# A change to a kernel

A Trainium2 kernel in raw Bass. Each change is traced through the code before it is run; then its result is given, and at the end why.

## The inputs

The reference program's inputs, by name, type and shape:

~~~text
x: float32 [128, 32, 512]
cond_128: float32 [128, 128]
fside_S_0: float32 [32]
L0_cond_weight: float32 [32, 8, 9]
L0_cond_c_weight: float32 [32, 128]
L0_ffn_base_W: float32 [512, 512]
L0_ffn_base_b: float32 [512]
L0_ffn_router_W: float32 [15, 512]
L0_ffn_router_b: float32 [15]
L0_ffn_A: float32 [8, 16, 512]
L0_ffn_B: float32 [8, 512, 16]
L0_ffn_expert_map: int32 [15]
~~~

## The kernel

This version passes the check below. Parts that the changes do not touch are left out, as marked.

~~~python
from contextlib import ExitStack
import concourse.bass as bass
from concourse import mybir
F32 = mybir.dt.float32
BF16 = mybir.dt.bfloat16
F32R = mybir.dt.float32r
I32 = mybir.dt.int32
ALU = mybir.AluOpType
ACT = mybir.ActivationFunctionType
AX_X = mybir.AxisListType.X
P = 128
N, C, L = 128, 32, 512
TAPS, GROUPS, PAD = 9, 4, 4
E, R = 8, 16
ROUTES = 2 * E - 1
TOP = E
LORA_SCALE = 32.0 / 16.0
LOWEST = -3.0e38
Q = P // C
TILES = N // Q
HALVES = 2
CH = C // HALVES
PAIR = 2 * Q
BP = P // CH
M = L // BP
MI = M + 1
BLOCKS = 2
RUNS = BP // 2
HR = E * R
FRONT = HR + ROUTES + 1
WIDE = FRONT + L
BANK = 512
HALF = L // 2
XRING = 4
UNROLL = 4
WARM_UP, WARM_BETWEEN, WARM_END = 9, 7, 5
def build(nc, x_blocks, x_rows, conv_w, cond, wide_w, up_w, biases, expert_map, out):
    ctx = ExitStack()
    with ctx:
        def sb(name, shape, dt=F32):
            return ctx.enter_context(nc.sbuf_tensor(name, shape, dt))
        def pb(name, shape):
            return ctx.enter_context(nc.psum_tensor(name, shape, F32))
        def sem(name):
            return ctx.enter_context(nc.semaphore(name))
        conv_sb = sb("conv_sb", [P, HALVES, BLOCKS, P])
        conv_hi = sb("conv_hi", [P, HALVES, BLOCKS, P], F32R)
        conv_lo = sb("conv_lo", [P, HALVES, BLOCKS, P], F32R)
        cond_in_sb = sb("cond_in_sb", [P, N + HALVES * P + HALVES])
        cond_t_sb = cond_in_sb[:, 0:N]
        cond_w_sb = cond_in_sb[:, N:N + HALVES * P].rearrange("p (h q) -> p h q", h=HALVES)
        conv_b_sb = cond_in_sb[:, N + HALVES * P:]
        cond_sb = sb("cond_sb", [P, HALVES, N])
# ... lines 54 to 65 left out
        ident = sb("ident", [P, P])
        zeros = sb("zeros", [P, L], BF16)
        zero_exp = sb("zero_exp", [P, 1])
        x_in = [sb(f"x_in{i}", [P, HALVES, PAIR, MI]) for i in range(2)]
        x_hi = [sb(f"x_hi{i}", [P, HALVES, PAIR, MI], F32R) for i in range(2)]
        x_lo = [sb(f"x_lo{i}", [P, HALVES, PAIR, MI], F32R) for i in range(2)]
        y_rows = [sb(f"y_rows{i}", [P, HALVES, PAIR, M]) for i in range(2)]
        xr = [sb(f"xr{i}", [P, L]) for i in range(XRING)]
        y = [sb(f"y{i}", [P, RUNS, P]) for i in range(2)]
# ... lines 75 to 88 left out
        hw = [sb(f"hw{i}", [P, E * R]) for i in range(2)]
        hw_hi = [sb(f"hw_hi{i}", [P, P], F32R) for i in range(2)]
        hw_lo = [sb(f"hw_lo{i}", [P, P], F32R) for i in range(2)]
        conv_ps = pb("conv_ps", [P, HALVES, PAIR, M])
        turn_ps = pb("turn_ps", [P, Q // 2, HALVES, BP, CH])
        hwt_ps = pb("hwt_ps", [P, BANK])
        wide_ps = [pb(f"wide_ps{i}", [P, 2, BANK]) for i in range(2)]
        first_ps = wide_ps[0][:, :, 0:Q * M].rearrange("p h (n m) -> p h n m", m=M)
        spare_ps = conv_ps[:, :, :, :].rearrange("p h n m -> p h (n m)")
        cond_ps = hwt_ps[:, 0:HALVES * N].rearrange("p (h n) -> p h n", h=HALVES)
        conv_w_in = sem("conv_w_in")
        cond_in = sem("cond_in")
# ... lines 101 to 104 left out
        zeros_ready = sem("zeros_ready")
        conv_hi_ready = sem("conv_hi_ready")
        conv_lo_ready = sem("conv_lo_ready")
        x_first_in = sem("x_first_in")
        x_hi_first = sem("x_hi_first")
        x_lo_first = sem("x_lo_first")
        y_rows_first = sem("y_rows_first")
        cond_summed = sem("cond_summed")
# ... lines 113 to 117 left out
        map_ready = sem("map_ready")
        ident_zeroed = sem("ident_zeroed")
        ident_ready = sem("ident_ready")
        x_loaded = [sem(f"x_loaded{i}") for i in range(2)]
        xr_loaded = [sem(f"xr_loaded{i}") for i in range(XRING)]
        stored = [sem(f"stored{i}") for i in range(XRING)]
        x_hi_ready = sem("x_hi_ready")
        x_lo_ready = sem("x_lo_ready")
        conv_done = sem("conv_done")
        y_rows_ready = sem("y_rows_ready")
        turned = sem("turned")
# ... lines 129 to 139 left out
        rest_ready = sem("rest_ready")
        chosen_ready = sem("chosen_ready")
# ... lines 142 to 151 left out
        def each_step(eng, step):
            for t in range(UNROLL):
                step(t, t % UNROLL, t // 2)
            with eng.Fori(1, TILES // UNROLL - 2) as group:
                for k in range(UNROLL):
                    step(group * UNROLL + k, k, group * (UNROLL // 2) + k // 2)
            for t in range(TILES - 2 * UNROLL, TILES + 1):
                step(t, t % UNROLL, t // 2)
        def from_tile(t, least):
            return not isinstance(t, int) or t >= least
        def up_to_tile(t, most):
            return not isinstance(t, int) or t <= most
        def copy_turned(copy, t, k, j, ready):
            for low in range(2):
                src = turn_ps[j * M:(j + 1) * M, :, :, low * RUNS:(low + 1) * RUNS, :]
                dst = y[k % 2][low * M:(low + 1) * M, :, j * (P // 2):(j + 1) * (P // 2)]
                copy(dst.rearrange("m r (a o) -> m a r o", o=CH),
                     src.rearrange("m a h r o -> m (a h) r o")).then_inc(ready, 1)
        def split_wide(eng, ops, runs):
            for r in runs:
                eng.wait_ge(wide_hi_ready, r + 1)
                ops.tensor_tensor(wide_lo[:, r, :], wide_sb[:, r, :],
                                  wide_hi[:, r, :].bitcast(F32), ALU.subtract)\
                    .then_inc(wide_lo_ready, 1)
        def sums_of(t, k):
            if isinstance(t, int) and t >= TILES - 2:
                return spare_ps if t == TILES - 2 else wide_ps[0][:, :, :]
            return wide_ps[k % 2][:, :, :]
        def hwt_of(t):
            if isinstance(t, int) and t == TILES - 1:
                return turn_ps[:, 0, 0, :, :].rearrange("p r o -> p (r o)")
            return hwt_ps[:, 0:P]
        def linear_sums(t, k):
            flat = sums_of(t, k).rearrange("p b n -> p (b n)")
            return flat[:, FRONT:FRONT + 2 * (BANK - FRONT)]\
                .rearrange("p (b n) -> p b n", b=2)[:, :, 0:HALF]
        block = ctx.enter_context(nc.Block())
        @block.sync
        def _(sync):
            sync.dma_start(x_in[0][:, :, 0:Q, :], x_blocks[0, :, :, 0:Q, :])\
                .then_inc(x_first_in, 16)
            sync.dma_start(conv_sb[:, :, :, :], conv_w).then_inc(conv_w_in, 16)
            sync.dma_start(cond_in_sb[:, :], cond).then_inc(cond_in, 16)
            sync.dma_start(x_in[0][:, :, Q:, :], x_blocks[0, :, :, Q:, :]).then_inc(x_loaded[0], 16)
            for r in range(0, RUNS, 2):
                sync.dma_start(wide_sb[:, r:r + 2, :], wide_w[:, r:r + 2, :])\
                    .then_inc(wide_in[r // 2], 16)
            sync.dma_start(x_in[1][:, :, :, :], x_blocks[1]).then_inc(x_loaded[1], 16)
            sync.dma_start(up_sb[:, :], up_w).then_inc(up_in, 16)
            sync.dma_start(xr[0][:, :], x_rows[0]).then_inc(xr_loaded[0], 16)
            sync.dma_start(xr[1][:, :], x_rows[1]).then_inc(xr_loaded[1], 16)
            sync.wait_ge(x_lo_first, 2)
            sync.dma_start(x_in[0][:, :, :, :], x_blocks[2]).then_inc(x_loaded[0], 16)
            sync.wait_ge(x_lo_first, 2 + HALVES)
            sync.dma_start(x_in[1][:, :, :, :], x_blocks[3]).then_inc(x_loaded[1], 16)
            def step(t, k, p):
                if k % 2 == 0 and up_to_tile(t, TILES - 10):
                    sync.wait_ge(x_lo_ready, p + 1)
                    sync.dma_start(x_in[k // 2][:, :, :, :], x_blocks[p + 4])\
                        .then_inc(x_loaded[k // 2], 16)
                if from_tile(t, 2):
                    sync.wait_ge(out_added, t - 1)
                    sync.dma_start(out[t - 2], xr[(k - 2) % XRING][:, :])\
                        .then_inc(stored[(k - 2) % XRING], 16)
                if from_tile(t, 1) and up_to_tile(t, TILES - 2):
                    i = (k + 1) % XRING
                    if from_tile(t, 3):
                        sync.wait_ge(stored[i], (t - 3 - i) * 4 + 16)
                    sync.dma_start(xr[i][:, :], x_rows[t + 1]).then_inc(xr_loaded[i], 16)
            each_step(sync, step)
            last = (TILES - 1) % XRING
            for b in range(2):
                columns = slice(b * HALF, (b + 1) * HALF)
                sync.wait_ge(out_added, TILES + b)
                sync.dma_start(out[TILES - 1, :, columns], xr[last][:, columns])\
                    .then_inc(stored[last], 16)
            for i in range(XRING):
                sync.wait_ge(stored[i], 16 * (TILES // XRING + (1 if i == last else 0)))
        @block.scalar
        def _(act):
            act.wait_ge(zeros_ready, 1)
            nc.scalar.activation(zero_exp[:, :], zeros[:, 0:1], ACT.Exp)
            act.wait_ge(conv_w_in, 16)
            for h in range(HALVES):
                nc.scalar.activation(conv_hi[:, h, :, :], conv_sb[:, h, :, :], ACT.Copy)\
                    .then_inc(conv_hi_ready, 1)
            act.wait_ge(x_loaded[0], 16)
            nc.scalar.activation(x_hi[0][:, :, Q:, :], x_in[0][:, :, Q:, :], ACT.Copy)\
                .then_inc(x_hi_ready, 1)
            def wide_high(runs):
                for r in runs:
                    act.wait_ge(wide_in[r // 2], 16)
                    nc.scalar.activation(wide_hi[:, r, :], wide_sb[:, r, :], ACT.Copy)\
                        .then_inc(wide_hi_ready, 1)
            def exponentials(t, k):
                act.wait_ge(shifted_ready, t + 1)
                nc.scalar.activation(exps[k % 2][:, :], shifted[k % 2][:, :], ACT.Exp,
                                     accum_out=total[k % 2][:, :]).then_inc(exps_ready, 1)
            def x_high(p, j):
                act.wait_ge(x_loaded[j], (p - j) * 8 + 16)
                act.wait_ge(conv_done, 2 * p - 2)
                nc.scalar.activation(x_hi[j][:, :, :, :], x_in[j][:, :, :, :], ACT.Copy)\
                    .then_inc(x_hi_ready, 1)
            def y_odd(t, k):
                if from_tile(t, 2):
                    act.wait_ge(y_lo_ready, t - 1)
                act.wait_ge(turned, t + 1)
                copy_turned(nc.scalar.copy, t, k, 1, y_odd_ready)
            def y_high(t, k):
                act.wait_ge(y_even_ready, 2 * t + 2)
                act.wait_ge(y_odd_ready, 2 * t + 2)
                if from_tile(t, 2):
                    act.wait_ge(linear_done, t - 1)
                nc.scalar.activation(y_hi[k % 2][:, :, :], y[k % 2][:, :, :], ACT.Copy)\
                    .then_inc(y_hi_ready, 1)
            def hw_high(t, k):
                if from_tile(t, 2):
                    act.wait_ge(out_done, t - 1)
                act.wait_ge(hwt_done, t + 1)
                nc.scalar.activation(hw_hi[k % 2][:, :], hwt_of(t), ACT.Copy)\
                    .then_inc(hw_hi_ready, 1)
            wide_high(range(RUNS // 2))
            y_odd(0, 0)
            y_high(0, 0)
            wide_high(range(RUNS // 2, RUNS))
            act.wait_ge(x_loaded[1], 16)
            nc.scalar.activation(x_hi[1][:, :, :, :], x_in[1][:, :, :, :], ACT.Copy)\
                .then_inc(x_hi_ready, 1)
            def step(t, k, p):
                if isinstance(t, int) and t == 0:
                    act.wait_ge(up_in, 16)
                    nc.scalar.activation(up_hi[:, :], up_sb[:, :], ACT.Copy,
                                         scale=LORA_SCALE).then_inc(up_hi_ready, 1)
                    y_odd(1, 1)
                    y_high(1, 1)
                    x_high(2, 0)
                elif isinstance(t, int) and t == TILES - 2:
                    exponentials(t - 1, k - 1)
                    y_odd(t + 1, k + 1)
                    y_high(t + 1, k + 1)
                    hw_high(t - 1, k - 1)
                elif isinstance(t, int) and t > TILES - 2:
                    exponentials(t - 1, k - 1)
                    if t == TILES:
                        hw_high(t - 2, k - 2)
                        hw_high(t - 1, k - 1)
                else:
                    exponentials(t - 1, k - 1)
                    if k % 2 == 0 and up_to_tile(t, TILES - 6):
                        x_high(p + 2, k // 2)
                    y_odd(t + 1, k + 1)
                    hw_high(t - 1, k - 1)
                    y_high(t + 1, k + 1)
            each_step(act, step)
        @block.gpsimd
        def _(pool):
            nc.gpsimd.memset(zeros[:, :], 0.0).then_inc(zeros_ready, 1)
            nc.gpsimd.memset(ident[:, :], 0.0).then_inc(ident_zeroed, 1)
            pool.wait_ge(ident_zeroed, 1)
            nc.gpsimd.affine_select(out=ident[:, :], in_=ident[:, :], compare_op=ALU.not_equal,
                                    fill=1.0, base=0, pattern=[[-1, P]], channel_multiplier=1)\
                .then_inc(ident_ready, 1)
            pool.dma_start(map_i[:, :], expert_map.partition_broadcast(P)).then_inc(map_in, 16)
            split_wide(pool, nc.gpsimd, range(1))
            pool.dma_start(biases_sb[:, :], biases.partition_broadcast(P)).then_inc(biases_in, 16)
            def bias_rows(t, k):
                pool.wait_ge(xr_loaded[k], (t - k) * 4 + 16)
                nc.gpsimd.tensor_tensor(xr[k][:, :], xr[k][:, :], base_b_sb[:, :], ALU.add)\
                    .then_inc(xr_biased, 1)
            def x_low(p, i):
                pool.wait_ge(x_hi_ready, p + 1)
                nc.gpsimd.tensor_tensor(x_lo[i][:, :, :, :], x_in[i][:, :, :, :],
                                        x_hi[i][:, :, :, :].bitcast(F32), ALU.subtract)\
                    .then_inc(x_lo_ready, 1)
            def y_low(t, k):
                pool.wait_ge(y_hi_ready, t + 1)
                nc.gpsimd.tensor_tensor(y_lo[k % 2][:, :, :], y[k % 2][:, :, :],
                                        y_hi[k % 2][:, :, :].bitcast(F32), ALU.subtract)\
                    .then_inc(y_lo_ready, 1)
            y_low(0, 0)
            pool.wait_ge(biases_in, 16)
            def step(t, k, p):
                if isinstance(t, int) and t in (0, TILES - 2):
                    y_low(t + 1, k + 1)
                    if t == 0:
                        x_low(p + 2, 0)
                    bias_rows(t, k)
                    return
                if k % 2 == 0 and up_to_tile(t, TILES - 6):
                    x_low(p + 2, k // 2)
                if up_to_tile(t, TILES - 2):
                    bias_rows(t, k)
                    y_low(t + 1, k + 1)
            each_step(pool, step)
            bias_rows(TILES - 1, (TILES - 1) % XRING)
        @block.tensor
        def _(pe):
            def keep_warm(bank, count):
                for n in range(count):
                    nc.tensor.matmul(bank, zeros[:, 0:P], zeros[:, :], start=True, stop=True)
            def conv(sums, i, h, first, last):
                n = 0
                for w, a in ((conv_hi, x_hi), (conv_lo, x_hi), (conv_hi, x_lo)):
                    for b in range(BLOCKS):
                        mm = nc.tensor.matmul(sums, w[:, h, b, :],
                                              a[i][:, h, first:last, b:b + M], start=n == 0,
                                              stop=n == 3 * BLOCKS - 1)
                        n += 1
                return mm
            def conv_half(t, k, p):
                pe.wait_ge(y_rows_ready, t + 1)
                if from_tile(t, 2):
                    pe.wait_ge(x_lo_ready, p)
                else:
                    pe.wait_ge(x_lo_first, t + 3)
                conv(conv_ps[:, k % 2, :, :], (k // 2 + 1) % 2, k % 2, 0, PAIR).then_inc(conv_done, 1)
            def turn(t, k):
                i = (k // 2) % 2
                if from_tile(t, 1):
                    pe.wait_ge(y_rows_ready, t + 2 - k % 2)
                    pe.wait_ge(y_even_ready, 2 * t)
                    pe.wait_ge(y_odd_ready, 2 * t)
                else:
                    pe.wait_ge(y_rows_first, HALVES)
                for a in range(Q // 2):
                    for h in range(HALVES):
                        first = Q * (k % 2) + 2 * a
                        mm = nc.tensor.transpose(
                            turn_ps[:, a, h, :, :].rearrange("p r o -> p (r o)"),
                            y_rows[i][:, h, first:first + 2, :].rearrange("p n m -> p (n m)"),
                            ident[:, :])
                mm.then_inc(turned, 1)
            FRONT_BANK, NEXT_BANK = 0, 1
            HIGH, W_REST, Y_REST = (y_hi, wide_hi), (y_hi, wide_lo), (y_lo, wide_hi)
# ... lines 386 to 469 left out
            def step(t, k, p):
                if isinstance(t, int) and t == 0:
                    return first_step()
                if not up_to_tile(t, TILES - 3):
                    return last_steps(t) if t == TILES - 2 else None
                conv_half(t, k, p)
                if from_tile(t, 2):
                    pe.wait_ge(out_added, t - 1)
                pe.wait_ge(y_lo_ready, t + 1)
                linear(t, k, range(RUNS // 2))
                turn(t + 1, k + 1)
                linear(t, k, range(RUNS // 2, RUNS - 1))
                turn_hw(t - 1, k - 1)
                linear(t, k, range(RUNS - 1, RUNS)).then_inc(linear_done, 1)
                up(t - 1, k - 1)
            each_step(pe, step)
        @block.vector
        def _(dve):
            def x_low_first(i, part):
                nc.vector.tensor_tensor(x_lo[i][part], x_in[i][part], x_hi[i][part].bitcast(F32),
                                        ALU.subtract).then_inc(x_lo_first, 1)
            def split_up():
                dve.wait_ge(up_hi_ready, 1)
                nc.vector.scalar_tensor_tensor(out=up_lo[:, :], in0=up_sb[:, :], scalar=LORA_SCALE,
                                               in1=up_hi[:, :].bitcast(F32), op0=ALU.mult,
                                               op1=ALU.subtract).then_inc(up_lo_ready, 1)
            def read_map():
                dve.wait_ge(map_in, 16)
                nc.vector.tensor_copy(map_f[:, :], map_i[:, :]).then_inc(map_ready, 1)
                dve.wait_ge(map_ready, 1)
                for e in range(E):
                    nc.vector.tensor_scalar(is_expert[:, e, :], map_f[:, :], float(e), None,
                                            ALU.is_equal).then_inc(map_ready, 1)
                dve.wait_ge(map_ready, 1 + E)
            def add_out(t, k):
                dve.wait_ge(xr_biased, t + 1)
                dve.wait_ge(out_done, t + 1)
                rows = xr[k][:, :].rearrange("p (b n) -> p b n", b=2)
                nc.vector.tensor_tensor(rows, linear_sums(t, k), rows, ALU.add)\
                    .then_inc(out_added, 1)
            def condition(t, k, p):
                i, h = (k // 2 + 1) % 2, k % 2
                if from_tile(t, 2):
                    dve.wait_ge(turned, t - k % 2)
                dve.wait_ge(conv_done, t + 3)
                c = cond_sb[:, h, bass.ds((p + 1) * PAIR, PAIR)]
                nc.vector.tensor_tensor(y_rows[i][:, h, :, :], conv_ps[:, h, :, :],
                                        c.unsqueeze(2).to_broadcast([P, PAIR, M]), ALU.add)\
                    .then_inc(y_rows_ready, 1)
            def choose(t, k):
                i = k % 2
                dve.wait_ge(linear_done, t + 1)
                nc.vector.tensor_tensor(logits[i][:, :], sums_of(t, k)[:, 0, HR:HR + ROUTES],
                                        router_b_sb[:, :], ALU.add).then_inc(logits_ready, 1)
                dve.wait_ge(logits_ready, t + 1)
                nc.vector.tensor_reduce(best[i][:, :], logits[i][:, :], AX_X, ALU.max)\
                    .then_inc(best_ready, 1)
                nc.vector.max(top[i][:, :], logits[i][:, :]).then_inc(top_ready, 1)
                dve.wait_ge(top_ready, t + 1)
                dve.wait_ge(best_ready, t + 1)
                nc.vector.tensor_scalar(shifted[i][:, :], logits[i][:, :], best[i][:, 0:1], None,
                                        ALU.subtract).then_inc(shifted_ready, 1)
            def mark(t, k):
                i = k % 2
                nc.vector.match_replace(rest[i][:, :], top[i][:, :], logits[i][:, :], LOWEST)\
                    .then_inc(rest_ready, 1)
                dve.wait_ge(rest_ready, t + 1)
                nc.vector.tensor_tensor(chosen[i][:, :], rest[i][:, :], logits[i][:, :],
                                        ALU.not_equal).then_inc(chosen_ready, 1)
            def weigh_routes(t, k):
                i = k % 2
                dve.wait_ge(exps_ready, t + 1)
                nc.vector.reciprocal(inv[i][:, :], total[i][:, :]).then_inc(inv_ready, 1)
                dve.wait_ge(chosen_ready, t + 1)
                dve.wait_ge(inv_ready, t + 1)
                nc.vector.scalar_tensor_tensor(out=weight[i][:, :], in0=exps[i][:, :],
                                               scalar=inv[i][:, 0:1], in1=chosen[i][:, :],
                                               op0=ALU.mult, op1=ALU.mult).then_inc(weight_ready, 1)
            def weigh_experts(t, k):
                i = k % 2
                dve.wait_ge(weight_ready, t + 1)
                nc.vector.tensor_tensor(spread[i][:, :, :], is_expert[:, :, :],
                                        weight[i][:, :].unsqueeze(1).to_broadcast([P, E, ROUTES]),
                                        ALU.mult).then_inc(spread_ready, 1)
                dve.wait_ge(spread_ready, t + 1)
                nc.vector.tensor_reduce(expert_w[i][:, :], spread[i][:, :, :], AX_X, ALU.add)\
                    .then_inc(expert_w_ready, 1)
                if from_tile(t, 2):
                    dve.wait_ge(hwt_done, t - 1)
                dve.wait_ge(expert_w_ready, t + 1)
                nc.vector.tensor_tensor(
                    hw[i][:, :].rearrange("p (e r) -> p e r", e=E),
                    sums_of(t, k)[:, 0, 0:HR].rearrange("p (e r) -> p e r", e=E),
                    expert_w[i][:, :].unsqueeze(2).to_broadcast([P, E, R]),
                    ALU.mult).then_inc(hw_ready, 1)
            def y_even(t, k):
                if from_tile(t, 2):
                    dve.wait_ge(y_lo_ready, t - 1)
                dve.wait_ge(turned, t + 1)
                copy_turned(nc.vector.tensor_copy, t, k, 0, y_even_ready)
            def hw_low(t, k):
                dve.wait_ge(hw_hi_ready, t + 1)
                if from_tile(t, 2):
                    dve.wait_ge(out_done, t - 1)
                nc.vector.tensor_tensor(hw_lo[k % 2][:, :], hwt_of(t),
                                        hw_hi[k % 2][:, :].bitcast(F32), ALU.subtract)\
                    .then_inc(hw_lo_ready, 1)
# ... lines 577 to 581 left out
            x_low_first(0, (every, every, slice(0, Q), every))
            for h in range(HALVES):
                dve.wait_ge(conv_hi_ready, h + 1)
                nc.vector.tensor_tensor(conv_lo[:, h, :, :], conv_sb[:, h, :, :],
                                        conv_hi[:, h, :, :].bitcast(F32), ALU.subtract)\
                    .then_inc(conv_lo_ready, 1)
            dve.wait_ge(x_hi_ready, 1)
            x_low_first(0, (every, every, slice(Q, PAIR), every))
            dve.wait_ge(cond_summed, 1)
            for h in range(HALVES):
                nc.vector.tensor_scalar(cond_sb[:, h, :], cond_ps[:, h, :], conv_b_sb[:, h:h + 1],
                                        None, ALU.add).then_inc(cond_biased, 1)
            dve.wait_ge(cond_biased, HALVES)
            for a, sums, ready in ((0, first_ps, y_rows_first),
                                   (1, conv_ps[:, :, Q:, :], y_rows_ready)):
                dve.wait_ge(conv_done, a + 1)
                own = slice(a * Q, (a + 1) * Q)
                for h in range(HALVES):
                    nc.vector.tensor_tensor(
                        y_rows[0][:, h, own, :], sums[:, h, :, :],
                        cond_sb[:, h, own].unsqueeze(2).to_broadcast([P, Q, M]), ALU.add)\
                        .then_inc(ready, 1)
                if a == 0:
                    y_even(0, 0)
            split_wide(dve, nc.vector, range(1, RUNS))
            dve.wait_ge(x_hi_ready, 2)
            for h in range(HALVES):
                x_low_first(1, (every, h, every, every))
            def step(t, k, p):
                if not isinstance(t, int) or 1 <= t < TILES - 2:
                    if from_tile(t, 2):
                        choose(t - 1, k - 1)
                        add_out(t - 2, (k - 2) % UNROLL)
                        mark(t - 1, k - 1)
                    weigh_routes(t - 1, k - 1)
                    condition(t, k, p)
                    weigh_experts(t - 1, k - 1)
                    y_even(t + 1, k + 1)
                    hw_low(t - 1, k - 1)
                elif t == 0:
                    y_even(1, 1)
                    split_up()
                    read_map()
                    dve.wait_ge(biases_in, 16)
                    choose(0, 0)
                    mark(0, 0)
                    condition(t, k, p)
                elif t == TILES - 2:
                    choose(t - 1, k - 1)
                    mark(t - 1, k - 1)
                    y_even(t + 1, k + 1)
                    weigh_routes(t - 1, k - 1)
                    add_out(t - 2, (k - 2) % UNROLL)
                    weigh_experts(t - 1, k - 1)
                elif t == TILES - 1:
                    choose(t - 1, k - 1)
                    mark(t - 1, k - 1)
                    hw_low(t - 2, k - 2)
                    weigh_routes(t - 1, k - 1)
                else:
                    choose(t - 1, k - 1)
                    mark(t - 1, k - 1)
                    weigh_experts(t - 2, k - 2)
                    weigh_routes(t - 1, k - 1)
                    weigh_experts(t - 1, k - 1)
                    hw_low(t - 2, k - 2)
                    add_out(t - 3, (k - 3) % UNROLL)
                    hw_low(t - 1, k - 1)
                    add_out(t - 2, (k - 2) % UNROLL)
# ... lines 651 to 657 left out
def kernel(x, cond_128, fside_S_0, L0_cond_weight, L0_cond_c_weight, L0_ffn_base_W, L0_ffn_base_b,
# ... lines 659 to 662 left out
    def in_turn_order(a):
        return np.asarray(a).reshape(TILES, 2, Q // 2, -1).transpose(0, 2, 1, 3).reshape(a.shape)
    x = np.asarray(x)
    per = C // GROUPS
    blocks = np.pad(in_turn_order(x), ((0, 0), (0, 0), (PAD, BP - PAD)))
    blocks = blocks.reshape(N // PAIR, PAIR, HALVES, CH, MI, BP).transpose(0, 5, 3, 2, 1, 4)
    w = np.asarray(L0_cond_weight)
    conv = np.zeros((BP, CH, HALVES, BLOCKS, BP, CH), w.dtype)
    for b in range(BLOCKS):
        for s in range(BP):
# ... lines 673 to 678 left out
    def by_output_row(a):
        a = np.asarray(a).reshape(HALVES, CH, -1)
        return np.stack([a] * BP).transpose(0, 2, 1, 3).reshape(P, HALVES, -1)
    def by_position(a):
        a = np.asarray(a).reshape(-1, M, 2, RUNS)
        return a.transpose(2, 1, 3, 0).reshape(P, RUNS, -1)
    columns = [by_position(L0_ffn_A), by_position(L0_ffn_router_W), by_position(L0_ffn_base_W)]
    columns[1] = np.pad(columns[1], ((0, 0), (0, 0), (0, FRONT - HR - ROUTES)))
    given = {
        "x_blocks": blocks.reshape(N // PAIR, P, HALVES, PAIR, MI),
        "x_rows": x.reshape(TILES, P, L),
        "conv_w": conv.reshape(P, HALVES, BLOCKS, P),
        "cond": np.concatenate([in_turn_order(cond_128).T,
# ... lines 692 to 700 left out
    for name, a in given.items():
        a = np.ascontiguousarray(a)
        arrays[name] = a
        args.append(nc.dram_tensor(name, a.shape, mybir.dt.from_np(a.dtype), kind="ExternalInput").ap())
    out = nc.dram_tensor("out", (TILES, P, L), F32, kind="ExternalOutput").ap()
# ... lines 706 to 709 left out
~~~

## The check

Each version is built for the chip and then run in the instruction-level simulator with its race detector on. The run must end, and the outputs must be finite and agree with the reference within bounds. A version can fail by a data race, a semaphore race, a deadlock, NaN or inf, wrong values, a read of memory that it has not written, or a refusal by the build. The simulator fills memory that was never written with NaN and refuses most reads of bytes that still belong to an earlier tile.

## Change 1, to the kernel above

~~~diff
--- before.py
+++ after.py
@@ -25,6 +25,9 @@
 M = L // BP
 MI = M + 1
 BLOCKS = 2
+MK = M // 2
+TERMS = 3
+START = 2
 RUNS = BP // 2
 HR = E * R
 FRONT = HR + ROUTES + 1
@@ -34,7 +37,7 @@
 XRING = 4
 UNROLL = 4
 WARM_UP, WARM_BETWEEN, WARM_END = 9, 7, 5
-def build(nc, x_blocks, x_rows, conv_w, cond, wide_w, up_w, biases, expert_map, out):
+def build(nc, x_start, x_even, x_odd, x_rows, conv_w, cond, wide_w, up_w, biases, expert_map, out):
     ctx = ExitStack()
     with ctx:
         def sb(name, shape, dt=F32):
@@ -44,8 +47,9 @@
         def sem(name):
             return ctx.enter_context(nc.semaphore(name))
         conv_sb = sb("conv_sb", [P, HALVES, BLOCKS, P])
-        conv_hi = sb("conv_hi", [P, HALVES, BLOCKS, P], F32R)
-        conv_lo = sb("conv_lo", [P, HALVES, BLOCKS, P], F32R)
+        conv_sum = sb("conv_sum", [P, HALVES, P])
+        conv_hi = sb("conv_hi", [P, HALVES, BLOCKS + 1, P], F32R)
+        conv_lo = sb("conv_lo", [P, HALVES, BLOCKS + 1, P], F32R)
         cond_in_sb = sb("cond_in_sb", [P, N + HALVES * P + HALVES])
         cond_t_sb = cond_in_sb[:, 0:N]
         cond_w_sb = cond_in_sb[:, N:N + HALVES * P].rearrange("p (h q) -> p h q", h=HALVES)
@@ -66,9 +70,14 @@
         ident = sb("ident", [P, P])
         zeros = sb("zeros", [P, L], BF16)
         zero_exp = sb("zero_exp", [P, 1])
-        x_in = [sb(f"x_in{i}", [P, HALVES, PAIR, MI]) for i in range(2)]
-        x_hi = [sb(f"x_hi{i}", [P, HALVES, PAIR, MI], F32R) for i in range(2)]
-        x_lo = [sb(f"x_lo{i}", [P, HALVES, PAIR, MI], F32R) for i in range(2)]
+        x_in = [sb(f"x_in{i}", [P, HALVES, PAIR, MI]) for i in range(START)]
+        x_hi = [sb(f"x_hi{i}", [P, HALVES, PAIR, MI], F32R) for i in range(START)]
+        x_lo = [sb(f"x_lo{i}", [P, HALVES, PAIR, MI], F32R) for i in range(START)]
+        even = [sb(f"even{i}", [P, HALVES, PAIR, MK + 1]) for i in range(2)]
+        terms = [sb(f"terms{i}", [P, HALVES, TERMS, PAIR, MK]) for i in range(2)]
+        terms_hi = [sb(f"terms_hi{i}", [P, HALVES, TERMS, PAIR, MK], F32R) for i in range(2)]
+        terms_lo = [sb(f"terms_lo{i}", [P, HALVES, TERMS, PAIR, MK], F32R) for i in range(2)]
+        common = sb("common", [P, PAIR, MK])
         y_rows = [sb(f"y_rows{i}", [P, HALVES, PAIR, M]) for i in range(2)]
         xr = [sb(f"xr{i}", [P, L]) for i in range(XRING)]
         y = [sb(f"y{i}", [P, RUNS, P]) for i in range(2)]
@@ -89,12 +98,15 @@
         hw = [sb(f"hw{i}", [P, E * R]) for i in range(2)]
         hw_hi = [sb(f"hw_hi{i}", [P, P], F32R) for i in range(2)]
         hw_lo = [sb(f"hw_lo{i}", [P, P], F32R) for i in range(2)]
-        conv_ps = pb("conv_ps", [P, HALVES, PAIR, M])
+        conv_banks = pb("conv_banks", [P, 2, BANK])
+        conv_ps = conv_banks[:, :, :].rearrange("p h (n m) -> p h n m", m=M)
+        own_ps = conv_banks[:, 0, :].rearrange("p (a n k) -> p a n k", a=2, k=MK)
+        common_ps = conv_banks[:, 1, 0:PAIR * MK].rearrange("p (n k) -> p n k", k=MK)
         turn_ps = pb("turn_ps", [P, Q // 2, HALVES, BP, CH])
         hwt_ps = pb("hwt_ps", [P, BANK])
         wide_ps = [pb(f"wide_ps{i}", [P, 2, BANK]) for i in range(2)]
         first_ps = wide_ps[0][:, :, 0:Q * M].rearrange("p h (n m) -> p h n m", m=M)
-        spare_ps = conv_ps[:, :, :, :].rearrange("p h n m -> p h (n m)")
+        spare_ps = conv_banks[:, :, :]
         cond_ps = hwt_ps[:, 0:HALVES * N].rearrange("p (h n) -> p h n", h=HALVES)
         conv_w_in = sem("conv_w_in")
         cond_in = sem("cond_in")
@@ -105,7 +117,12 @@
         zeros_ready = sem("zeros_ready")
         conv_hi_ready = sem("conv_hi_ready")
         conv_lo_ready = sem("conv_lo_ready")
+        conv_summed = sem("conv_summed")
+        conv_sum_hi_ready = sem("conv_sum_hi_ready")
+        conv_sum_lo_ready = sem("conv_sum_lo_ready")
         x_first_in = sem("x_first_in")
+        x_second_in = sem("x_second_in")
+        x_third_in = sem("x_third_in")
         x_hi_first = sem("x_hi_first")
         x_lo_first = sem("x_lo_first")
         y_rows_first = sem("y_rows_first")
@@ -118,11 +135,15 @@
         map_ready = sem("map_ready")
         ident_zeroed = sem("ident_zeroed")
         ident_ready = sem("ident_ready")
-        x_loaded = [sem(f"x_loaded{i}") for i in range(2)]
+        terms_loaded = [sem(f"terms_loaded{i}") for i in range(2)]
         xr_loaded = [sem(f"xr_loaded{i}") for i in range(XRING)]
         stored = [sem(f"stored{i}") for i in range(XRING)]
         x_hi_ready = sem("x_hi_ready")
-        x_lo_ready = sem("x_lo_ready")
+        differences_ready = sem("differences_ready")
+        terms_hi_ready = sem("terms_hi_ready")
+        terms_lo_ready = sem("terms_lo_ready")
+        common_done = sem("common_done")
+        common_ready = sem("common_ready")
         conv_done = sem("conv_done")
         y_rows_ready = sem("y_rows_ready")
         turned = sem("turned")
@@ -188,27 +209,29 @@
         block = ctx.enter_context(nc.Block())
         @block.sync
         def _(sync):
-            sync.dma_start(x_in[0][:, :, 0:Q, :], x_blocks[0, :, :, 0:Q, :])\
+            sync.dma_start(x_in[0][:, :, 0:Q, :], x_start[0, :, :, 0:Q, :])\
                 .then_inc(x_first_in, 16)
             sync.dma_start(conv_sb[:, :, :, :], conv_w).then_inc(conv_w_in, 16)
             sync.dma_start(cond_in_sb[:, :], cond).then_inc(cond_in, 16)
-            sync.dma_start(x_in[0][:, :, Q:, :], x_blocks[0, :, :, Q:, :]).then_inc(x_loaded[0], 16)
+            sync.dma_start(x_in[0][:, :, Q:, :], x_start[0, :, :, Q:, :]).then_inc(x_second_in, 16)
             for r in range(0, RUNS, 2):
                 sync.dma_start(wide_sb[:, r:r + 2, :], wide_w[:, r:r + 2, :])\
                     .then_inc(wide_in[r // 2], 16)
-            sync.dma_start(x_in[1][:, :, :, :], x_blocks[1]).then_inc(x_loaded[1], 16)
+            sync.dma_start(x_in[1][:, :, :, :], x_start[1]).then_inc(x_third_in, 16)
             sync.dma_start(up_sb[:, :], up_w).then_inc(up_in, 16)
             sync.dma_start(xr[0][:, :], x_rows[0]).then_inc(xr_loaded[0], 16)
             sync.dma_start(xr[1][:, :], x_rows[1]).then_inc(xr_loaded[1], 16)
-            sync.wait_ge(x_lo_first, 2)
-            sync.dma_start(x_in[0][:, :, :, :], x_blocks[2]).then_inc(x_loaded[0], 16)
-            sync.wait_ge(x_lo_first, 2 + HALVES)
-            sync.dma_start(x_in[1][:, :, :, :], x_blocks[3]).then_inc(x_loaded[1], 16)
+            def load_terms(q, i):
+                sync.dma_start(even[i][:, :, :, :], x_even[q - START])\
+                    .then_inc(terms_loaded[i], 16)
+                sync.dma_start(terms[i][:, :, TERMS - 1, :, :], x_odd[q - START])\
+                    .then_inc(terms_loaded[i], 16)
+            load_terms(2, 0)
+            load_terms(3, 1)
             def step(t, k, p):
                 if k % 2 == 0 and up_to_tile(t, TILES - 10):
-                    sync.wait_ge(x_lo_ready, p + 1)
-                    sync.dma_start(x_in[k // 2][:, :, :, :], x_blocks[p + 4])\
-                        .then_inc(x_loaded[k // 2], 16)
+                    sync.wait_ge(terms_lo_ready, p + 1)
+                    load_terms(p + 4, k // 2)
                 if from_tile(t, 2):
                     sync.wait_ge(out_added, t - 1)
                     sync.dma_start(out[t - 2], xr[(k - 2) % XRING][:, :])\
@@ -233,9 +256,9 @@
             nc.scalar.activation(zero_exp[:, :], zeros[:, 0:1], ACT.Exp)
             act.wait_ge(conv_w_in, 16)
             for h in range(HALVES):
-                nc.scalar.activation(conv_hi[:, h, :, :], conv_sb[:, h, :, :], ACT.Copy)\
+                nc.scalar.activation(conv_hi[:, h, 0:BLOCKS, :], conv_sb[:, h, :, :], ACT.Copy)\
                     .then_inc(conv_hi_ready, 1)
-            act.wait_ge(x_loaded[0], 16)
+            act.wait_ge(x_second_in, 16)
             nc.scalar.activation(x_hi[0][:, :, Q:, :], x_in[0][:, :, Q:, :], ACT.Copy)\
                 .then_inc(x_hi_ready, 1)
             def wide_high(runs):
@@ -247,11 +270,13 @@
                 act.wait_ge(shifted_ready, t + 1)
                 nc.scalar.activation(exps[k % 2][:, :], shifted[k % 2][:, :], ACT.Exp,
                                      accum_out=total[k % 2][:, :]).then_inc(exps_ready, 1)
-            def x_high(p, j):
-                act.wait_ge(x_loaded[j], (p - j) * 8 + 16)
-                act.wait_ge(conv_done, 2 * p - 2)
-                nc.scalar.activation(x_hi[j][:, :, :, :], x_in[j][:, :, :, :], ACT.Copy)\
-                    .then_inc(x_hi_ready, 1)
+            def terms_high(q, i, t):
+                act.wait_ge(differences_ready, 2 * q - 2)
+                if from_tile(t, 3):
+                    act.wait_ge(conv_done, t + 2)
+                for h in range(HALVES):
+                    nc.scalar.activation(terms_hi[i][:, h, :, :, :], terms[i][:, h, :, :, :],
+                                         ACT.Copy).then_inc(terms_hi_ready, 1)
             def y_odd(t, k):
                 if from_tile(t, 2):
                     act.wait_ge(y_lo_ready, t - 1)
@@ -274,7 +299,7 @@
             y_odd(0, 0)
             y_high(0, 0)
             wide_high(range(RUNS // 2, RUNS))
-            act.wait_ge(x_loaded[1], 16)
+            act.wait_ge(x_third_in, 16)
             nc.scalar.activation(x_hi[1][:, :, :, :], x_in[1][:, :, :, :], ACT.Copy)\
                 .then_inc(x_hi_ready, 1)
             def step(t, k, p):
@@ -284,7 +309,10 @@
                                          scale=LORA_SCALE).then_inc(up_hi_ready, 1)
                     y_odd(1, 1)
                     y_high(1, 1)
-                    x_high(2, 0)
+                    terms_high(2, 0, t)
+                    act.wait_ge(conv_summed, 1)
+                    nc.scalar.activation(conv_hi[:, :, BLOCKS, :], conv_sum[:, :, :], ACT.Copy)\
+                        .then_inc(conv_sum_hi_ready, 1)
                 elif isinstance(t, int) and t == TILES - 2:
                     exponentials(t - 1, k - 1)
                     y_odd(t + 1, k + 1)
@@ -296,9 +324,9 @@
                         hw_high(t - 2, k - 2)
                         hw_high(t - 1, k - 1)
                 else:
+                    if k % 2 == 0 and up_to_tile(t, TILES - 6):
+                        terms_high(p + 2, k // 2, t)
                     exponentials(t - 1, k - 1)
-                    if k % 2 == 0 and up_to_tile(t, TILES - 6):
-                        x_high(p + 2, k // 2)
                     y_odd(t + 1, k + 1)
                     hw_high(t - 1, k - 1)
                     y_high(t + 1, k + 1)
@@ -312,17 +340,20 @@
                                     fill=1.0, base=0, pattern=[[-1, P]], channel_multiplier=1)\
                 .then_inc(ident_ready, 1)
             pool.dma_start(map_i[:, :], expert_map.partition_broadcast(P)).then_inc(map_in, 16)
+            pool.wait_ge(conv_w_in, 16)
+            nc.gpsimd.tensor_tensor(conv_sum[:, :, :], conv_sb[:, :, 0, :], conv_sb[:, :, 1, :],
+                                    ALU.add).then_inc(conv_summed, 1)
             split_wide(pool, nc.gpsimd, range(1))
             pool.dma_start(biases_sb[:, :], biases.partition_broadcast(P)).then_inc(biases_in, 16)
             def bias_rows(t, k):
                 pool.wait_ge(xr_loaded[k], (t - k) * 4 + 16)
                 nc.gpsimd.tensor_tensor(xr[k][:, :], xr[k][:, :], base_b_sb[:, :], ALU.add)\
                     .then_inc(xr_biased, 1)
-            def x_low(p, i):
-                pool.wait_ge(x_hi_ready, p + 1)
-                nc.gpsimd.tensor_tensor(x_lo[i][:, :, :, :], x_in[i][:, :, :, :],
-                                        x_hi[i][:, :, :, :].bitcast(F32), ALU.subtract)\
-                    .then_inc(x_lo_ready, 1)
+            def terms_low(q, i):
+                pool.wait_ge(terms_hi_ready, (q - START + 1) * HALVES)
+                nc.gpsimd.tensor_tensor(terms_lo[i][:, :, :, :, :], terms[i][:, :, :, :, :],
+                                        terms_hi[i][:, :, :, :, :].bitcast(F32), ALU.subtract)\
+                    .then_inc(terms_lo_ready, 1)
             def y_low(t, k):
                 pool.wait_ge(y_hi_ready, t + 1)
                 nc.gpsimd.tensor_tensor(y_lo[k % 2][:, :, :], y[k % 2][:, :, :],
@@ -331,17 +362,24 @@
             y_low(0, 0)
             pool.wait_ge(biases_in, 16)
             def step(t, k, p):
-                if isinstance(t, int) and t in (0, TILES - 2):
-                    y_low(t + 1, k + 1)
-                    if t == 0:
-                        x_low(p + 2, 0)
-                    bias_rows(t, k)
-                    return
-                if k % 2 == 0 and up_to_tile(t, TILES - 6):
-                    x_low(p + 2, k // 2)
-                if up_to_tile(t, TILES - 2):
-                    bias_rows(t, k)
-                    y_low(t + 1, k + 1)
+                if k % 2 == 0:
+                    if from_tile(t, 1) and up_to_tile(t, TILES - 6):
+                        terms_low(p + 2, k // 2)
+                    if up_to_tile(t, TILES - 2):
+                        y_low(t + 1, k + 1)
+                    if isinstance(t, int) and t == 0:
+                        terms_low(2, 0)
+                        pool.wait_ge(conv_sum_hi_ready, 1)
+                        nc.gpsimd.tensor_tensor(conv_lo[:, :, BLOCKS, :], conv_sum[:, :, :],
+                                                conv_hi[:, :, BLOCKS, :].bitcast(F32),
+                                                ALU.subtract).then_inc(conv_sum_lo_ready, 1)
+                    if isinstance(t, int) and t == TILES - 2:
+                        bias_rows(t, k)
+                else:
+                    if up_to_tile(t, TILES - 2):
+                        bias_rows(t - 1, k - 1)
+                        bias_rows(t, k)
+                        y_low(t + 1, k + 1)
             each_step(pool, step)
             bias_rows(TILES - 1, (TILES - 1) % XRING)
         @block.tensor
@@ -359,12 +397,25 @@
                         n += 1
                 return mm
             def conv_half(t, k, p):
-                pe.wait_ge(y_rows_ready, t + 1)
-                if from_tile(t, 2):
-                    pe.wait_ge(x_lo_ready, p)
-                else:
+                if not from_tile(t, START):
+                    pe.wait_ge(y_rows_ready, t + 1)
                     pe.wait_ge(x_lo_first, t + 3)
-                conv(conv_ps[:, k % 2, :, :], (k // 2 + 1) % 2, k % 2, 0, PAIR).then_inc(conv_done, 1)
+                    conv(conv_ps[:, k, :, :], 1, k, 0, PAIR).then_inc(conv_done, 1)
+                    return
+                i, h = (k // 2 + 1) % 2, k % 2
+                if not from_tile(t, START + 1):
+                    pe.wait_ge(conv_sum_lo_ready, 1)
+                pe.wait_ge(y_rows_ready, t + 2)
+                pe.wait_ge(terms_lo_ready, p)
+                for j in (TERMS - 1, 0, 1):
+                    sums = common_ps if j == TERMS - 1 else own_ps[:, j, :, :]
+                    for w, a in ((conv_hi, terms_hi), (conv_lo, terms_hi), (conv_hi, terms_lo)):
+                        mm = nc.tensor.matmul(sums, w[:, h, j, :], a[i][:, h, j, :, :],
+                                              start=w is conv_hi and a is terms_hi,
+                                              stop=a is terms_lo)
+                    if j == TERMS - 1:
+                        mm.then_inc(common_done, 1)
+                mm.then_inc(conv_done, 1)
             def turn(t, k):
                 i = (k // 2) % 2
                 if from_tile(t, 1):
@@ -507,15 +558,40 @@
                 rows = xr[k][:, :].rearrange("p (b n) -> p b n", b=2)
                 nc.vector.tensor_tensor(rows, linear_sums(t, k), rows, ALU.add)\
                     .then_inc(out_added, 1)
+            def add_condition(rows, sums, c, ready):
+                batches = c.shape[1]
+                nc.vector.tensor_tensor(
+                    rows.rearrange("p n (a k) -> p n k a", a=2),
+                    sums.rearrange("p n (k a) -> p n k a", a=2),
+                    c.unsqueeze(2).unsqueeze(3).to_broadcast([P, batches, MK, 2]), ALU.add)\
+                    .then_inc(ready, 1)
+            def condition_common(t, k, p):
+                dve.wait_ge(common_done, t - 1)
+                if from_tile(t, START + 1):
+                    dve.wait_ge(y_rows_ready, t + 2)
+                c = cond_sb[:, k % 2, bass.ds((p + 1) * PAIR, PAIR)]
+                nc.vector.tensor_tensor(common[:, :, :], common_ps,
+                                        c.unsqueeze(2).to_broadcast([P, PAIR, MK]), ALU.add)\
+                    .then_inc(common_ready, 1)
             def condition(t, k, p):
                 i, h = (k // 2 + 1) % 2, k % 2
                 if from_tile(t, 2):
                     dve.wait_ge(turned, t - k % 2)
                 dve.wait_ge(conv_done, t + 3)
-                c = cond_sb[:, h, bass.ds((p + 1) * PAIR, PAIR)]
-                nc.vector.tensor_tensor(y_rows[i][:, h, :, :], conv_ps[:, h, :, :],
-                                        c.unsqueeze(2).to_broadcast([P, PAIR, M]), ALU.add)\
+                if not from_tile(t, START):
+                    c = cond_sb[:, h, (p + 1) * PAIR:(p + 2) * PAIR]
+                    add_condition(y_rows[i][:, h, :, :], conv_ps[:, h, :, :], c, y_rows_ready)
+                    return
+                dve.wait_ge(common_ready, t - 1)
+                nc.vector.tensor_tensor(
+                    y_rows[i][:, h, :, :].rearrange("p n (a k) -> p a n k", a=2), own_ps,
+                    common[:, :, :].unsqueeze(1).to_broadcast([P, 2, PAIR, MK]), ALU.add)\
                     .then_inc(y_rows_ready, 1)
+            def difference(q, i, j):
+                dve.wait_ge(terms_loaded[i], (q - i) * 16)
+                nc.vector.tensor_tensor(terms[i][:, :, j, :, :], even[i][:, :, :, j:j + MK],
+                                        terms[i][:, :, TERMS - 1, :, :], ALU.subtract)\
+                    .then_inc(differences_ready, 1)
             def choose(t, k):
                 i = k % 2
                 dve.wait_ge(linear_done, t + 1)
@@ -525,6 +601,8 @@
                 nc.vector.tensor_reduce(best[i][:, :], logits[i][:, :], AX_X, ALU.max)\
                     .then_inc(best_ready, 1)
                 nc.vector.max(top[i][:, :], logits[i][:, :]).then_inc(top_ready, 1)
+            def shift(t, k):
+                i = k % 2
                 dve.wait_ge(top_ready, t + 1)
                 dve.wait_ge(best_ready, t + 1)
                 nc.vector.tensor_scalar(shifted[i][:, :], logits[i][:, :], best[i][:, 0:1], None,
@@ -582,8 +660,8 @@
             x_low_first(0, (every, every, slice(0, Q), every))
             for h in range(HALVES):
                 dve.wait_ge(conv_hi_ready, h + 1)
-                nc.vector.tensor_tensor(conv_lo[:, h, :, :], conv_sb[:, h, :, :],
-                                        conv_hi[:, h, :, :].bitcast(F32), ALU.subtract)\
+                nc.vector.tensor_tensor(conv_lo[:, h, 0:BLOCKS, :], conv_sb[:, h, :, :],
+                                        conv_hi[:, h, 0:BLOCKS, :].bitcast(F32), ALU.subtract)\
                     .then_inc(conv_lo_ready, 1)
             dve.wait_ge(x_hi_ready, 1)
             x_low_first(0, (every, every, slice(Q, PAIR), every))
@@ -597,10 +675,8 @@
                 dve.wait_ge(conv_done, a + 1)
                 own = slice(a * Q, (a + 1) * Q)
                 for h in range(HALVES):
-                    nc.vector.tensor_tensor(
-                        y_rows[0][:, h, own, :], sums[:, h, :, :],
-                        cond_sb[:, h, own].unsqueeze(2).to_broadcast([P, Q, M]), ALU.add)\
-                        .then_inc(ready, 1)
+                    add_condition(y_rows[0][:, h, own, :], sums[:, h, :, :], cond_sb[:, h, own],
+                                  ready)
                 if a == 0:
                     y_even(0, 0)
             split_wide(dve, nc.vector, range(1, RUNS))
@@ -612,22 +688,32 @@
                     if from_tile(t, 2):
                         choose(t - 1, k - 1)
                         add_out(t - 2, (k - 2) % UNROLL)
-                        mark(t - 1, k - 1)
+                        shift(t - 1, k - 1)
+                    mark(t - 1, k - 1)
+                    if from_tile(t, START):
+                        condition_common(t, k, p)
                     weigh_routes(t - 1, k - 1)
                     condition(t, k, p)
                     weigh_experts(t - 1, k - 1)
                     y_even(t + 1, k + 1)
+                    if up_to_tile(t, TILES - 7):
+                        difference(p + 3, (k // 2 + 1) % 2, k % 2)
                     hw_low(t - 1, k - 1)
                 elif t == 0:
                     y_even(1, 1)
                     split_up()
+                    for j in range(2):
+                        difference(2, 0, j)
                     read_map()
                     dve.wait_ge(biases_in, 16)
                     choose(0, 0)
+                    shift(0, 0)
                     mark(0, 0)
                     condition(t, k, p)
+                    difference(3, 1, 0)
                 elif t == TILES - 2:
                     choose(t - 1, k - 1)
+                    shift(t - 1, k - 1)
                     mark(t - 1, k - 1)
                     y_even(t + 1, k + 1)
                     weigh_routes(t - 1, k - 1)
@@ -635,11 +721,13 @@
                     weigh_experts(t - 1, k - 1)
                 elif t == TILES - 1:
                     choose(t - 1, k - 1)
+                    shift(t - 1, k - 1)
                     mark(t - 1, k - 1)
                     hw_low(t - 2, k - 2)
                     weigh_routes(t - 1, k - 1)
                 else:
                     choose(t - 1, k - 1)
+                    shift(t - 1, k - 1)
                     mark(t - 1, k - 1)
                     weigh_experts(t - 2, k - 2)
                     weigh_routes(t - 1, k - 1)
@@ -666,6 +754,7 @@
     per = C // GROUPS
     blocks = np.pad(in_turn_order(x), ((0, 0), (0, 0), (PAD, BP - PAD)))
     blocks = blocks.reshape(N // PAIR, PAIR, HALVES, CH, MI, BP).transpose(0, 5, 3, 2, 1, 4)
+    blocks = blocks.reshape(N // PAIR, P, HALVES, PAIR, MI)
     w = np.asarray(L0_cond_weight)
     conv = np.zeros((BP, CH, HALVES, BLOCKS, BP, CH), w.dtype)
     for b in range(BLOCKS):
@@ -680,12 +769,14 @@
         a = np.asarray(a).reshape(HALVES, CH, -1)
         return np.stack([a] * BP).transpose(0, 2, 1, 3).reshape(P, HALVES, -1)
     def by_position(a):
-        a = np.asarray(a).reshape(-1, M, 2, RUNS)
-        return a.transpose(2, 1, 3, 0).reshape(P, RUNS, -1)
+        a = np.asarray(a).reshape(-1, MK, 2, 2, RUNS)
+        return a.transpose(3, 2, 1, 4, 0).reshape(P, RUNS, -1)
     columns = [by_position(L0_ffn_A), by_position(L0_ffn_router_W), by_position(L0_ffn_base_W)]
     columns[1] = np.pad(columns[1], ((0, 0), (0, 0), (0, FRONT - HR - ROUTES)))
     given = {
-        "x_blocks": blocks.reshape(N // PAIR, P, HALVES, PAIR, MI),
+        "x_start": blocks[:START],
+        "x_even": blocks[START:, ..., 0::2],
+        "x_odd": blocks[START:, ..., 1::2],
         "x_rows": x.reshape(TILES, P, L),
         "conv_w": conv.reshape(P, HALVES, BLOCKS, P),
         "cond": np.concatenate([in_turn_order(cond_128).T,
~~~

### Trace

1. Hunks in order.
 - Constants MK=32, TERMS=3, START=2; `build` takes `x_start`, `x_even`, `x_odd`.
 - `conv_sum` is new and `conv_hi`/`conv_lo` gain a third block. `even`, `terms`, `terms_hi`, `terms_lo`, `common` are new.
 - PSUM: `conv_banks` [P,2,512] carries `conv_ps`, `own_ps` (bank 0), `common_ps` (bank 1) and `spare_ps`.
 - Semaphores: `x_loaded` and `x_lo_ready` go; `x_second_in`, `x_third_in`, `terms_loaded`, `differences_ready`, `terms_hi_ready`, `terms_lo_ready`, `common_done`, `common_ready` and the `conv_sum` ones arrive.
 - Sync: `load_terms`, two DMAs per pair. Scalar: `terms_high`, moved first in a step, plus the summed weights. GpSimd: `conv_sum`, `terms_low`, `bias_rows` regrouped by twos. Tensor: `conv_half` in three groups.
 - Vector: `add_condition`, `condition_common`, `difference`; `shift` is split from `choose`; the `mark` call is re-indented in `step`.
 - Host: even/odd slices, and `by_position` reordered.

2. Algebra. With x odd as the shared term, output 2k = (W0+W1)x[2k+1] + W0(x[2k]-x[2k+1]). Output 2k+1 = the same common term + W1(x[2k+2]-x[2k+1]). `difference` uses `even[..., j:j+MK]` minus slot 2, and the weights are `w[:, h, j, :]`, with slot 2 holding the sum. MI=65 gives 33 evens and 32 odds, matching the buffers. The values agree.

3. Position order. `y_rows` is now (a,k) with m=2k+a. `add_condition` writes rows as n,k,a with a stepping 32 and reads sums with a stepping 1. `by_position` reshapes to (out,k,a,low,r) and transposes to (low,a,k,r,out). Partition low*64+a*32+k agrees with `copy_turned`.

4. Load counts. Each `load_terms` adds 32. `difference` waits for `(q - i) * 16`: q=2,i=0 gives 32; q=3,i=1 gives 32; q=4,i=0 gives 64. Could two loads in flight mix? The second load of a buffer waits for `terms_lo_ready` of p+1, which follows the differences that needed the first 32. Each wait takes the full total, as the Trainium skill's DMA page asks. Last trip: sync t=22 loads q=15; `difference` at t=24 and 25 handles q=15; `terms_high` at t=26 handles q=15.

5. Reuse of `terms_hi`. At t=4, q=4 writes buffer 0, read by PE at t=2 and 3. `act.wait_ge(conv_done, t + 2)` is 6, and conv_half(3) brings the count to 6. `differences_ready` reaches 2 and 3 at t=0, 4 at t=1, 5 at t=2, 6 at t=3, against 2q-2 = 2, 4, 6. `terms_lo` follows `terms_hi_ready` at 2, 4, 6.

6. PSUM. Does PE overwrite banks that VectorE still reads? conv_half(t) waits `y_rows_ready` t+2, which condition(t-1) supplies: two initial increments plus t. While VectorE reads `common_ps` in bank 1, PE writes bank 0. The j=0 and j=1 groups share bank 0, but the first is finished before the second's `start`, and clearing bits leaves data, per the PSUM page of the Trainium skill. Eight banks in all are used: 2+1+1+4.

7. `common`: `common_done` at t=2 is 1 = t-1. From t=3 the writer waits `y_rows_ready` t+2, so condition(t-1) has read the old contents. `condition` waits `common_ready` t-1. Ordered.

8. GpSimd order. Pool t=0: y_low(1), terms_low(2), `conv_lo` slot 2 after `conv_sum_hi_ready`. ScalarE supplies that after `conv_summed`, issued early on Pool, so no cycle. t=1: bias 0 and 1. add_out(0) at VectorE t=2 needs 1; add_out(28) at t=30 needs 29, given by pool t=29; pool t=30 gives 31. Each tile is biased once.

9. Initial and tail code. `x_hi_ready` reaches 1 and 2 for VectorE's two waits. `first_step`, `last_steps`, `linear` and `turn_hw` are partly left out and are not judged. The new elementwise operands have at most three free dimensions, or are contiguous as in `terms_low`; VectorE's PSUM reads take one PSUM tensor each.

10. `choose`, `shift` and `mark`. `shift` is called after every `choose`: at t=0, from t=2 in the loop, at 30, 31 and 32. Is `mark` called once per tile? The t==0 branch keeps `choose(0, 0)`, `shift(0, 0)`, `mark(0, 0)`. In the general branch `mark(t - 1, k - 1)` now sits outside `if from_tile(t, 2):`, so at t=1 it runs as mark(0, 0) again.

11. Counts by hand. After t=0: `rest_ready`=1, `chosen_ready`=1. At t=1 the second `match_replace` writes `rest[0]` and then `dve.wait_ge(rest_ready, t + 1)` inside mark asks for 1. That is already met by the first increment, so the next `tensor_tensor(chosen[0], rest[0], logits[0], not_equal)` reads `rest[0]` with nothing holding it behind the write. No instruction stands between them.

12. Does queue order close it? The Vector engine page of the Trainium skill warns that the drain after every op does not make a same-engine read-after-write safe. The wait present is stale by one, so it closes nothing.

13. Later trips. At t=2 mark(1,1) asks `rest_ready` >= 2, already 2 from t=1, while `rest[1]` has only just been issued for its first write. The following read is unordered, and now the old contents differ (never written). Middle, t=10: mark(9) asks 10 and the count is already 10. At the tail, t=32, the offset of one persists. `chosen_ready` runs one ahead as well: `weigh_routes` at t=1 asks 1 while the second write of `chosen[0]` may still be running. No decrement restores either count.

14. Weighing. The double `mark(0, 0)` puts `rest_ready` and `chosen_ready` one ahead for every tile. The first consequence is an unordered write and read of `rest[0]` at t=1, on every schedule. Stale or NaN data from `rest[1]` would come later. The increments all come from one engine in order, so this is less a semaphore race than missing ordering on data. The forecast is a data race.

Verdict before the run: it fails with a data race (chance of passing: 4 in 100).

### Result

The version failed with a data race.

~~~text
RaceCondition: Single-core race (core 0)
WRITE(rest0) without proper synchronization with prior op READ(rest0) which is DVE instruction #38, but this WRITE is only synchronized with DVE instructions through #37.
Prior Instruction I-1660 : DVE TensorTensor wait:S[rest_ready]>=1 out=[dt.float32@chosen0_set:[[15, 128], [1, 15]]] in=[dt.float32@rest0_set:[[15, 128], [1, 15]], dt.float32@logits0_set:[[15, 128], [1, 15]]] op=AluOpType.not_equal  update:S[chosen_ready]++1
Current Instruction I-1665 : DVE MatchReplace out=[dt.float32@rest0_set:[[15, 128], [1, 15]]] in=[dt.float32@top0_set:[[8, 128], [1, 8]], dt.float32@logits0_set:[[15, 128], [1, 15]]] imm_value=-3e+38  update:S[rest_ready]++1
~~~

## Trying a fix

Steps 10 and 11 found it. The message's READ(rest0) by I-1660, DVE instruction #38, is the `tensor_tensor` of `mark(0, 0)` at t=0; the unordered WRITE(rest0) by I-1665 is the `match_replace` of the repeated `mark(0, 0)` at t=1, synchronized only through #37.

~~~diff
--- before.py
+++ after.py
@@ -690,5 +690,5 @@
                         add_out(t - 2, (k - 2) % UNROLL)
                         shift(t - 1, k - 1)
-                    mark(t - 1, k - 1)
+                        mark(t - 1, k - 1)
                     if from_tile(t, START):
                         condition_common(t, k, p)
~~~

Tile 0 is marked only at t=0, and `mark` runs once for each tile, so `rest_ready` and `chosen_ready` again equal t + 1 after `mark` of tile t. Each wait then covers its own write, and `weigh_routes` covers the read of `rest` before the next reuse. No wait gains a higher target than it can reach. The residual risk is a fault in the new convolution or the left-out tail that the early stop hid; the recounted waits make this unlikely. Chance of passing: 91 in 100.

The patched version passed the check.

The run confirms that calling `mark` once per tile satisfies the check; the patched version was not run on a chip. The patch cures the fault for the check, adds no wait, and gives up only the `mark` call at t=1. Dropping `mark(0, 0)` from the t=0 branch would also leave one call, but no run tried it. "Steps 10 and 11 found it" holds for the double call; step 11 follows a different access pair.

## Why change 1 failed

The message concerns a write after a read, whereas step 11 follows the read after the second write. Before the second `match_replace`, the Vector queue has waited for `rest_ready` 1, which covers the first `match_replace`, but for no count of `chosen_ready`, which the first `not_equal` raises when it is done. That wait stands in `weigh_routes`, after `mark` in the step, and `condition` and `difference(3, 1, 0)` in between do not name it. The rule is the checker's: a Vector write needs a wait or an explicit drain that covers an earlier Vector read of the same bytes.

Before the change, one call per tile protected these lines. The next write of `rest[0]` is `mark(2, 2)` at t=3, after `weigh_routes(0, 0)` at t=1 has waited for `chosen_ready` 1. The patch restores that order.

On a chip. This kernel was not run on a chip.

The trace in hindsight. Step 10 decided it, with the double call at t=1. Step 11 is right about the lines, but the pair it follows is not the one reported. Step 14 is false in "The first consequence is an unordered write and read of `rest[0]`": the first is the second mark's write after the first mark's read.

The stale waits of steps 11 to 13 recount correctly (t=2 asks for 2 with 2 already there), but no run shows them; the patched version removes them too. Its pass supports steps 2 to 9 in the simulator, including the left-out lines noted in step 9.

To carry over, for the check. When a call moves out of a start-up condition, list which tile each early step passes to it. If a tile comes twice, check the second call's first write against the first call's last read, as well as the semaphore counts.
